# A change to a kernel

A Trainium2 kernel in raw Bass. Each change is traced through the code before it is run; then its result is given, and at the end why.

## The inputs

From the reference program:

~~~python
kernel_name = 'mk_seq_preln_d2_jaxref_r8_0a0efd'
~~~

The reference program's inputs, by name, type and shape:

~~~text
L0_attn_x: float32 [8, 256, 128]
L0_attn_qkv_w: float32 [384, 128]
L0_attn_qkv_b: float32 [384]
L0_attn_out_w: float32 [128, 128]
L0_attn_out_b: float32 [128]
L0_attn_decay_alpha: float32 [16]
L0_ffn_weight: float32 [128, 128]
L0_ffn_aux_weight1: float32 [128, 128]
L0_ffn_aux_weight2: float32 [128, 128]
L0_ffn_bias: float32 [128]
L1_attn_W_q: float32 [128, 128]
L1_attn_W_k: float32 [128, 128]
L1_attn_W_v: float32 [128, 128]
L1_attn_W_o: float32 [128, 128]
L1_attn_W_down_kv: float32 [128, 32]
L1_attn_W_up_k: float32 [32, 128]
L1_attn_W_up_v: float32 [32, 128]
L1_ffn_k0: bool [256, 512]
L1_ffn_k1: bool [512, 512]
L1_ffn_k2: bool [512, 128]
L1_ffn_s0: float32 []
L1_ffn_s1: float32 []
L1_ffn_s2: float32 []
~~~

## The kernel

This version passes the check below. Parts that the changes do not touch are left out, as marked.

~~~python
from contextlib import ExitStack
import concourse.bass as bass
from concourse import mybir
F32 = mybir.dt.float32
F16 = mybir.dt.float16
I32 = mybir.dt.int32
U32 = mybir.dt.uint32
U8 = mybir.dt.uint8
ACT = mybir.ActivationFunctionType
ALU = mybir.AluOpType
P = 128
B, T, D = 8, 256, 128
H, HD = 16, 8
ITEMS = 2 * B
HEADS = ITEMS * H
QT = T // P
HALF = H // 2
FEAT = 512
EPS = 1e-5
LAMBDA = 0.01
NEG_BIG = -3.0e38
SCALE = (HD ** -0.5, D ** -0.5)
PART_ROWS = 2 * HD
# ... lines 24 to 28 left out
SHARED = {"qk": 7, "acc": 7, "att": 7, "proj": 7, "xn": 7, "v": 6, "ft": 6, "f0": 6, "out": 6,
          "h0": 6, "h1": 6, "h2": 6, "h3": 7}
ENDING = {15: {"acc": 4, "att": 0, "proj": 1, "ft": 4, "h0": 6, "h1": 7, "h2": 4, "h3": 6, "out": 7},
          14: {"h2": 1, "h3": 2, "out": 3}}
SLOTS = {
    "qk": (2, 2), "v": (3, 3), "xn": (14, 14), "stats0": (2, 2), "stats1": (3, 3), "mean": (4, 4), "norm": (10, 10),
    "hi": (4, 4), "low": (4, 4), "pool_norm": (8, 8), "pool_ffn": (0, 0), "bias": (12, 12),
    "acc_out": (6, 6), "acc": (8, 8), "acc_out0": (8, 8), "acc_out1": (8, 8), "acc_out2": (9, 9), "att": (10, 10),
    "proj": (12, 12), "f_stats0": (13, 13), "f_stats1": (14, 14), "f_mean": (15, 15), "f_norm": (1, 1),
    "ft": (4, 4), "f0": (6, 6), "f0_add": (8, 8), "low_in": (5, 5), "h0": (7, 7), "low0": (8, 8), "h1": (11, 11),
    "low1": (12, 12), "h2_out": (1, 1), "low2": (2, 2), "h3_out": (6, 6), "low3": (7, 7), "out": (10, 10),
}
ORDER = [HALF * r + 2 * j + e for r in range(2) for e in range(2) for j in range(4)]
def layer_of(item):
    return item // B
def has(item):
    return 0 <= item < ITEMS
def has0(item):
# ... lines 47 to 54 stand in the diff
    with ExitStack() as ctx:
        program(nc, ctx, a)
def program(nc, ctx, a):
    def sb(name, shape, dt=F32):
        return ctx.enter_context(nc.sbuf_tensor(name, shape, dt))
    def sem(name):
        return ctx.enter_context(nc.semaphore(name))
    def need(eng, semaphore, value):
        if value > 0:
            eng.wait_ge(semaphore, value)
    x_sb = sb("x_sb", [P, B * QT, D])
    ident = sb("ident", [P, P])
    w0_raw = sb("w0_raw", [P, 4, D])
# ... lines 68 to 72 left out
    bias0_rows = sb("bias0_rows", [3, D])
    bias0_cols = sb("bias0_cols", [P, 3])
# ... lines 75 to 84 left out
    w0_t = sb("w0_t", [P, 4, D])
# ... lines 86 to 88 left out
    wa_t = sb("wa_t", [P, D])
    w_eff = sb("w_eff", [P, 3, D])
    bias_row = sb("bias_row", [1, D])
    bias_bc = sb("bias_bc", [P, D])
    bq_s = sb("bq_s", [P, 2])
    ones_row = sb("ones_row", [1, P])
    eps_c = sb("eps_c", [P, QT])
    mhalf = sb("mhalf", [P, QT])
# ... lines 97 to 102 stand in the diff
    toe_abs = sb("toe_abs", [P, 3 * P])
    adist = sb("adist", [P, H, 3 * P])
    decay = sb("decay", [P, 3 * P])
    w_ff0 = sb("w_ff0", [P, FEAT], F16)
    w_ff1 = sb("w_ff1", [P, 4, FEAT], F16)
    w_ff2 = sb("w_ff2", [P, 4, D], F16)
    stack = sb("stack", [P, 2, 2, H, T], F16)
    vpad = sb("vpad", [P, 2, QT, H, 32])
    scored = sb("scored", [P, RING, QT, T])
    probs = sb("probs", [P, RING, QT, T])
# ... lines 113 to 115 left out
    xf = sb("xf", [P, 2, T])
    parts = sb("parts", [P, 2, 2, T], F16)
    stats = sb("stats", [P, QT, 6])
    mv = sb("mv", [P, QT, 2])
    vpe = sb("vpe", [P, 2 * QT])
    negmean = sb("negmean", [P, QT])
    rstd = sb("rstd", [P, QT])
    xn = sb("xn", [P, QT, D])
    xn_t = sb("xn_t", [P, 4, T])
    acc_sb = sb("acc_sb", [P, 2 * T])
    rden = sb("rden", [P, 4, 8])
    att = sb("att", [P, QT, D])
    att_t = sb("att_t", [P, T])
# ... lines 129 to 134 left out
    fxn_t = sb("fxn_t", [P, T])
    fth = sb("fth", [P, T])
    fx16 = sb("fx16", [P, 2, T], F16)
    fr = sb("fr", [P, 2, 2 * T])
    fh = sb("fh", [P, 2, 2, 4, T], F16)
    outb = sb("outb", [P, 2, T])
    bank = [ctx.enter_context(nc.psum_tensor(f"bank{i}", [P, 512], F32)) for i in range(8)]
    ps_score, ps_acc = bank[0:2], bank[ACC_BANK]
    dqk = [nc.dram_tensor(f"dqk{p}", [2, 4, HD, H, T], F16, kind="Internal").ap() for p in range(2)]
    x_d = a["L0_attn_x"].rearrange("b (t p) d -> p (b t) d", p=P)
    out_d = a["out"].rearrange("b (t p) d -> p (b t) d", p=P)
    ld_x0 = sem("ld_x0")
# ... lines 147 to 152 stand in the diff
    ld_bf = sem("ld_bf")
    ld_s = sem("ld_s")
    ld_alpha = sem("ld_alpha")
    bf_zero = sem("bf_zero")
    id_ready = sem("id_ready")
    iota_ready = sem("iota_ready")
    const_ready = sem("const_ready")
    stack_clear = [sem("stack_clear0"), sem("stack_clear1")]
    vpad_zero = sem("vpad_zero")
    w0_ps = sem("w0_ps")
    w0_sb = sem("w0_sb")
    bq_ready = sem("bq_ready")
    wkv_ready = sem("wkv_ready")
    wp_ps = sem("wp_ps")
    wp_sb = sem("wp_sb")
    brow_ready = sem("brow_ready")
    dve_setup = sem("dve_setup")
# ... lines 170 to 176 stand in the diff
    s2_ready = sem("s2_ready")
    wff_ready = sem("wff_ready")
    ln_stats = sem("ln_stats")
    ln_rstd = sem("ln_rstd")
    ln_xn = sem("ln_xn")
    xnt_ps = sem("xnt_ps")
# ... lines 183 to 191 stand in the diff
    score_ps = sem("score_ps")
    max_ready = sem("max_ready")
    shifted = sem("shifted")
    turned = sem("turned")
    probs_ready = sem("probs_ready")
    pv_done = sem("pv_done")
    acc_ready = sem("acc_ready")
    acct_ps = sem("acct_ps")
# ... lines 200 to 221 left out
    def x_item(item):
        b = item % B
        return x_sb[:, b * QT:(b + 1) * QT, :]
    proj = ((w0_t[:, 0, :], w0_t[:, 1, :], w0_t[:, 2, :], w0_t[:, 3, :]),
            (w1_raw[:, 0, :], w_eff[:, 0, :], w_eff[:, 1, :], w1_raw[:, 3, :]))
    last_reader = {}
    def bank_free(pe, bank_index):
        if bank_index in last_reader:
            pe.wait_ge(*last_reader[bank_index])
    def pe_weights(pe, step):
        b = (6, 7, 6)[step]
        ps = bank[b]
        if step == 0:
            pe.wait_ge(wkv_ready, 1)
            bank_free(pe, b)
            pe.transpose(ps[:, 0:D], wkv[:, :], ident[:, :])
            pe.transpose(ps[:, D:2 * D], ffn0_raw[:, 0, :], ident[:, :])
            mm = pe.matmul(ps[0:1, 2 * D:3 * D], bias0_cols[:, 2:3], w0_t[:, 3, :], start=True, stop=True)
        elif step == 1:
            pe.wait_ge(wp_sb, 1)
            bank_free(pe, b)
            pe.matmul(ps[0:32, 0:D], down_raw[:, :], wt2[:, 0, :], start=True, stop=True)
            pe.matmul(ps[:, D:2 * D], ffn0_raw[:, 1, :], wt2[:, 1, :], start=True, stop=True)
            pe.wait_ge(brow_ready, 1)
            mm = pe.matmul(ps[:, 2 * D:3 * D], ones_row[:, :], bias_row[:, :], start=True, stop=True)
        else:
            pe.wait_ge(wp_sb, 2)
            pe.matmul(ps[:, 0:D], down_t[:, :], up_raw[:, 0, :], start=True, stop=True)
            pe.matmul(ps[:, D:2 * D], down_t[:, :], up_raw[:, 1, :], start=True, stop=True)
            mm = pe.matmul(ps[:, 2 * D:3 * D], wa_t[:, :], ffn0_raw[:, 2, :], start=True, stop=True)
        mm.then_inc(wp_ps, 1)
        last_reader[b] = (wp_sb, step + 1)
    def act_weights(act, step):
        ps = bank[(6, 7, 6)[step]]
        act.wait_ge(wp_ps, step + 1)
        if step == 0:
            cp = act.activation(wt2[:, :, :].rearrange("p n d -> p (n d)"), ps[:, 0:2 * D], ACT.Copy)
        elif step == 1:
            act.activation(down_t[:, :], ps[0:32, 0:D], ACT.Copy)
            act.activation(wa_t[:, :], ps[:, D:2 * D], ACT.Copy)
            cp = act.activation(bias_bc[:, :], ps[:, 2 * D:3 * D], ACT.Copy)
        else:
            cp = act.activation(w_eff[:, :, :].rearrange("p n d -> p (n d)"), ps[:, 0:3 * D], ACT.Copy)
# ... lines 265 to 275 stand in the diff
                           stack[0:K_SCORE, par, 1, h, :], start=True, stop=True)
        mm.then_inc(score_ps, 1)
    def pe_turn(pe, c):
        pe.wait_ge(shifted, c + 1)
        need(pe, probs_ready, c + 1 - len(TURN_BANKS))
        out, r = turn_bank(c), c % RING
        for t in range(QT):
            pe.matmul(out[:, :].rearrange("p (k t q) -> p t k q", k=QT, t=QT)[:, t, :, :],
# ... lines 284 to 286 left out
        for k in range(QT):
            for t in range(QT):
                mm = pe.matmul(out[:, k * T + t * P:k * T + (t + 1) * P], scored[:, r, t, k * P:(k + 1) * P],
                               ident[:, :], start=False, stop=True, is_transpose=True, skip_group_check=True)
        mm.then_inc(turned, 1)
    def pe_pv(pe, it, g):
        pe.wait_ge(probs_ready, H * it + 4 * g + 4)
        if g == 0:
            need(pe, acc_ready, it)
            pe.wait_ge(v_sb, it + 1)
        r, e = g // 2, g % 2
        for t in range(QT):
            for j in range(4):
                mm = pe.matmul(ps_acc[32 * j:32 * j + 32, r * T:(r + 1) * T],
                               vpad[:, it % 2, t, HALF * r + 2 * j + e, :], probs[:, (4 * g + j) % RING, t, :],
                               start=(e == 0 and t == 0), stop=(e == 1 and t == 1))
        mm.then_inc(pv_done, 1)
    def pe_transpose_pair(pe, b, src):
        for t in range(QT):
            mm = pe.transpose(bank[b][:, t * P:(t + 1) * P], src[:, t, :], ident[:, :])
        return mm
    def pe_hidden(pe, it, g, tiles):
# ... lines 309 to 316 left out
        for j in tiles:
# ... lines 318 to 320 left out
            for n, (w, v) in enumerate(terms):
                mm = pe.matmul(bank[b][:, j * T:(j + 1) * T], w, v, start=(n == 0), stop=(n == len(terms) - 1))
        if tiles[-1] == 1:
            mm.then_inc(h_ps, 1)
            last_reader[b] = (h_sb, 4 * n1 + g + 1)
    def pe_qk(pe, it):
        b = bank_of("qk", it)
        pe.wait_ge(xnt_sb, it + 1)
        bank_free(pe, b)
        for w in range(2):
# ... lines 331 to 337 stand in the diff
        return mm
    def pe_v(pe, it):
        b = bank_of("v", it)
        bank_free(pe, b)
        pe_token_product(pe, b, xn_t[:, it % 4, :], proj[layer_of(it)][2]).then_inc(v_ps, 1)
        last_reader[b] = (v_sb, it + 1)
    def pe_acc_t(pe, it):
        b = bank_of("acc", it)
        pe.wait_ge(acc_ready, it + 1)
        bank_free(pe, b)
        for blk in range(4):
            mm = pe.transpose(bank[b][:, blk * P:(blk + 1) * P], acc_sb[:, blk * P:(blk + 1) * P], ident[:, :])
        mm.then_inc(acct_ps, 1)
        last_reader[b] = (att_ready, it + 1)
    def pe_att_t(pe, it):
# ... lines 353 to 356 left out
        last_reader[b] = (attt_sb, it + 1)
    def pe_proj(pe, it):
        b = bank_of("proj", it)
        pe.wait_ge(attt_sb, it + 1)
        bank_free(pe, b)
        pe_token_product(pe, b, att_t, proj[layer_of(it)][3]).then_inc(proj_ps, 1)
        last_reader[b] = (x_attended, it + 1)
    def pe_ft(pe, it):
# ... lines 365 to 368 left out
        last_reader[b] = (ft_sb, it + 1)
    def pe_f0(pe, it):
# ... lines 371 to 373 left out
        for t in range(QT):
            out = bank[b][:, t * D:(t + 1) * D]
            pe.matmul(out, fxn_t[:, t * P:(t + 1) * P], w_eff[:, 2, :], start=True, stop=False)
            mm = pe.matmul(out, ones16[:, :], bf16[:, :], start=False, stop=True)
        mm.then_inc(f0_ps, 1)
        last_reader[b] = (f0_tanh, it + 1)
    def pe_out(pe, it):
# ... lines 381 to 383 left out
        for t in range(QT):
            for n, (k, p) in enumerate([(k, p) for k in range(4) for p in range(2)]):
                mm = pe.matmul(bank[b][:, t * D:(t + 1) * D], fh[:, 1, p, k, t * P:(t + 1) * P],
                               w_ff2[:, k, :], start=(n == 0), stop=(n == 7))
        mm.then_inc(h2_ps, 1)
        last_reader[b] = (out_ready, it - B + 1)
    def pe_xn_t(pe, it):
        b = bank_of("xn", it)
        pe.wait_ge(ln_xn, it + 1)
        bank_free(pe, b)
        pe_transpose_pair(pe, b, xn).then_inc(xnt_ps, 1)
        last_reader[b] = (xnt_sb, it + 1)
    def pe_iteration(pe, i):
        a0, f, late = i - 1, i - 2, i - 3
        for s in range(H):
            c = H * i + s
# ... lines 400 to 405 left out
            if s == 0 and has1(late):
                pe_hidden(pe, late, 2, [1])
            if s == at("qk", i) and has(i + 2):
                pe_qk(pe, i + 2)
# ... lines 410 to 413 left out
            if s in (4, 6) and has1(late):
# ... lines 415 to 419 left out
            for g in range(2):
                if s == at(f"h{g}", i) and has1(f):
                    pe_hidden(pe, f, g, [0, 1])
            if s == at("out", i) and has1(late):
                pe_out(pe, late)
            if s == at("att", i) and has(a0):
                pe_att_t(pe, a0)
            if s == at("proj", i) and has(a0):
                pe_proj(pe, a0)
            if s == at("xn", i) and has(i + 3):
# ... lines 430 to 437 stand in the diff
        pe_hidden(pe, a, 2, [1])
        pe_turn(pe, HEADS - 3)
        pe_pv(pe, c, 2)
        pe_turn(pe, HEADS - 2)
        pe_ft(pe, b)
        pe_turn(pe, HEADS - 1)
        pe_hidden(pe, a, 3, [0, 1])
        pe_pv(pe, c, 3)
# ... lines 446 to 467 left out
    def dve_ln_stats(dve, n, tiles):
        if n == 0:
            dve.wait_ge(ld_x0, 16)
        elif n == 1:
            dve.wait_ge(ld_x1, 16)
        elif n == 3:
            dve.wait_ge(ld_x, 16)
        elif layer_of(n) == 1:
            dve.wait_ge(x_ffn0, n - B + 1)
        dve_stats(dve, x_item(n), stats, ln_stats, tiles)
    def dve_ln_mean(dve, n):
        need(dve, ln_xn, n)
        dve_mean(dve, n, stats, mv, ln_stats)
    def dve_max(dve, c):
        it, s = c // H, c % H
        h, r = ORDER[s], c % RING
        if c == H * B:
            dve.wait_ge(tab1_ready, 1)
        dve.wait_ge(score_ps, c + 1)
        need(dve, turned, c + 1 - RING)
        one = layer_of(it) == 1
        tab = decay[:, :] if one else adist[:, h, :]
        for t in range(QT):
            red = dve.tensor_tensor_reduce(
                scored[:, r, t, :], ps_score[s % 2][:, t * T:(t + 1) * T],
                tab[:, (1 - t) * P:(1 - t) * P + T], 1.0, NEG_BIG, ALU.mult if one else ALU.add, ALU.max,
# ... lines 494 to 504 stand in the diff
        if step == 0:
            dve.wait_ge(acct_ps, m + 1)
            den = acc.rearrange("p (b j c) -> p b j c", b=4, c=16)
            dve.reciprocal(rden[:, :, :], den[:, :, :, HD]).then_inc(rden_ready, 1)
            return
        if step == 1:
            dve.wait_ge(rden_ready, m + 1)
            need(dve, attt_ps, m)
        t = step - 1
        num = acc.rearrange("p (r t j c) -> p t r j c", r=2, t=2, c=16)[:, t, :, :, 0:HD]
        rd = rden[:, t:4:2, :].unsqueeze(3).to_broadcast([P, 2, 8, HD])
        tt = dve.tensor_tensor(att[:, t, :].rearrange("p (r j c) -> p r j c", r=2, c=HD), num, rd, ALU.mult)
        if step == 2:
            tt.then_inc(att_ready, 1)
    def dve_residual(dve, m):
# ... lines 520 to 522 left out
        dve.tensor_tensor(x_item(m), bank[bank_of("proj", m)][:, 0:T].rearrange("p (t d) -> p t d", t=QT), x_item(m),
                          ALU.add).then_inc(x_attended, 1)
# ... lines 525 to 527 left out
    def dve_f_mean(dve, f):
        need(dve, f_xn, f)
        dve_mean(dve, f, fstats, fmv, f_stats)
    def dve_out(dve, it):
# ... lines 532 to 535 left out
        dve.scalar_tensor_tensor(out=outb[:, b % 2, :], in0=bank[bank_of("out", it)][:, 0:T], scalar=s_cols[:, 2:3],
                                 in1=x_item(b).rearrange("p t d -> p (t d)"),
                                 op0=ALU.mult, op1=ALU.add).then_inc(out_ready, 1)
    def dve_iteration(dve, i):
        n = i + 3
        for s in range(H):
            dve_max(dve, H * i + s)
            for t in range(QT):
                if s == at(f"stats{t}", i) and has(n):
                    dve_ln_stats(dve, n, [t])
            if s == at("mean", i) and has(n):
                dve_ln_mean(dve, n)
            if s == at("hi", i) and has(i + 2):
                dve_hi(dve, i + 2)
            for step in range(3):
                if s == at(f"acc_out{step}", i) and has(i - 1):
                    dve_attention(dve, i - 1, step)
            if s == at("out", i) and has1(i - 3):
                dve_out(dve, i - 3)
            if s == at("proj", i) and has(i - 1):
                dve_residual(dve, i - 1)
            for t in range(QT):
                if s == at(f"f_stats{t}", i) and has(i - 1):
# ... lines 559 to 564 stand in the diff
            if i == 0 and s == 5:
                dve.wait_ge(ld_bo, 16)
                dve.wait_ge(wp_sb, 1)
                dve.tensor_tensor(bias_row[:, :], bank[6][0:1, 2 * D:3 * D], bo_row[:, :],
                                  ALU.add).then_inc(brow_ready, 1)
    def dve_end(dve):
        a, b, c = ITEMS - 3, ITEMS - 2, ITEMS - 1
        low_hidden(dve, a, 2)
        low_input(dve, b)
        low_hidden(dve, a, 3)
        low_hidden(dve, b, 0)
        for step in range(3):
            dve_attention(dve, c, step)
# ... lines 578 to 589 left out
    def act_hidden(act, it, g):
# ... lines 591 to 594 left out
        need(act, h_lo, n - 1)
        if g in (0, 1):
            need(act, h_ps, 4 * (it - B))
        else:
            need(act, h2_ps, it - B)
        l, b = g // 2, bank_of(f"h{g}", it)
        act.activation(fh[:, l, 0, 2 * (g % 2):2 * (g % 2) + 2, :], bank[b][:, :].rearrange("p (k c) -> p k c", k=2),
                       ACT.Relu, scale=s2_cols[:, l:l + 1])
        act.activation(fr[:, g % 2, :], bank[b][:, :], ACT.Relu, scale=s2_cols[:, l:l + 1]).then_inc(h_sb, 1)
    def act_exp(act, c):
        act.wait_ge(turned, c + 1)
        if c % 4 == 0:
            need(act, pv_done, c // 4 - 1)
        act.activation(probs[:, c % RING, :, :], turn_bank(c)[:, :].rearrange("p (a c) -> p a c", a=2),
# ... lines 609 to 618 stand in the diff
        else:
            act.activation(xf[:, :, :].rearrange("p a c -> p (a c)"), ps[:, :], ACT.Copy).then_inc(qk_out, 1)
    def act_v(act, it):
        act.wait_ge(v_ps, it + 1)
        need(act, pv_done, 4 * (it - 1))
        if it == 0:
            act.wait_ge(const_ready, 2)
        dst = vpad[:, it % 2, :, :, :].rearrange("p t (g e) (f c) -> p (t g) e f c", e=2, f=2)
        src = bank[bank_of("v", it)][:, 0:T].rearrange("p (g e c) -> p g e c", e=2, c=HD)
        for e in range(2):
            cp = act.activation(dst[:, :, e, e, 0:HD], src[:, :, e, :], ACT.Copy)
        cp.then_inc(v_sb, 1)
    def act_acc(act, m):
        act.wait_ge(pv_done, 4 * (m + 1))
        need(act, acct_ps, m)
        act.activation(acc_sb[:, :], ps_acc[:, :], ACT.Copy).then_inc(acc_ready, 1)
    def act_ft(act, f):
        ps = bank[bank_of("ft", f)]
        act.wait_ge(ft_ps, f + 1)
        if layer_of(f) == 0:
            need(act, f0_ps, f)
        else:
            need(act, f_lo, f - B)
            if f == B:
                act.wait_ge(f0_ps, B)
            need(act, h_ps, 4 * (f - B) - 2)
            act.activation(fx16[:, 0, :], ps[:, 0:T], ACT.Copy)
        act.activation(fxn_t[:, :], ps[:, 0:T], ACT.Copy).then_inc(ft_sb, 1)
    def act_att(act, m):
        act.wait_ge(attt_ps, m + 1)
        need(act, proj_ps, m)
        act.activation(att_t[:, :], bank[bank_of("att", m)][:, 0:T], ACT.Copy).then_inc(attt_sb, 1)
    def act_tanh(act, f):
        act.wait_ge(f0_ps, f + 1)
        need(act, x_ffn0, f)
        act.activation(fth[:, :], bank[bank_of("f0", f)][:, 0:T], ACT.Tanh).then_inc(f0_tanh, 1)
    def act_xn(act, n):
        act.wait_ge(xnt_ps, n + 1)
        need(act, v_ps, n - 3)
        act.activation(xn_t[:, n % 4, :], bank[bank_of("xn", n)][:, 0:T], ACT.Copy).then_inc(xnt_sb, 1)
    def act_norm_ffn(act, f):
        act_norm(act, f, fnegmean, frstd, fxn, f_rstd, f_xn, ft_ps)
    def act_norm_attention(act, n):
        act_norm(act, n, negmean, rstd, xn, ln_rstd, ln_xn, xnt_ps)
    def act_norm(act, it, nm, r, out, r_sem, xn_sem, out_sem):
        act.wait_ge(r_sem, 3 * (it + 1))
        need(act, out_sem, it)
        for t in range(QT):
            cp = act.activation(out[:, t, :], x_item(it)[:, t, :], ACT.Identity, bias=nm[:, t:t + 1],
                                scale=r[:, t:t + 1])
        cp.then_inc(xn_sem, 1)
    def act_iteration(act, i):
        for s in range(H):
            c = H * i + s
            if c >= LAG:
                act_exp(act, c - LAG)
            if s == at("h2_out", i) and has1(i - 3):
# ... lines 676 to 678 left out
            if s == at("qk", i) and has(i + 2):
                act_qk(act, i + 2)
# ... lines 681 to 686 left out
            if s == at("h3_out", i) and has1(i - 3):
                act_hidden(act, i - 3, 3)
            if s == at("f0", i) and has0(i - 2):
                act_tanh(act, i - 2)
            for g in range(2):
                if s == at(f"h{g}", i) and has1(i - 2):
                    act_hidden(act, i - 2, g)
            if s == at("att", i) and has(i - 1):
                act_att(act, i - 1)
            if s == at("norm", i) and has(i + 3):
                act_norm_attention(act, i + 3)
# ... lines 698 to 707 stand in the diff
        act_hidden(act, a, 2)
        act_exp(act, HEADS - 3)
        act_norm_ffn(act, b)
        act_exp(act, HEADS - 2)
        act_ft(act, b)
        act_exp(act, HEADS - 1)
        act_hidden(act, a, 3)
        act_acc(act, c)
# ... lines 716 to 724 left out
    def pool_norm(pool, it, m, v, nm, r, st_sem, r_sem, xn_sem):
        pool.wait_ge(st_sem, 4 * (it + 1))
        need(pool, xn_sem, it)
        pool.tensor_tensor(v[:, QT:2 * QT], m[:, :, 0], minus1[:, :], ALU.mult)
        pool.tensor_tensor(v[:, 0:QT], m[:, :, 1], eps_c[:, :], ALU.add).then_inc(r_sem, 1)
        pool.wait_ge(r_sem, 3 * it + 1)
        pool.tensor_tensor(r[:, :], v[:, 0:QT], mhalf[:, :], ALU.pow).then_inc(r_sem, 1)
        pool.wait_ge(r_sem, 3 * it + 2)
        pool.tensor_tensor(nm[:, :], v[:, QT:2 * QT], r[:, :], ALU.mult).then_inc(r_sem, 1)
    def pool_norm_attention(pool, it):
        pool_norm(pool, it, mv, vpe, negmean, rstd, ln_stats, ln_rstd, ln_xn)
    def pool_norm_ffn(pool, f):
        pool_norm(pool, f, fmv, fvpe, fnegmean, frstd, f_stats, f_rstd, f_xn)
    def pool_shift(pool, c):
        r = c % RING
        pool.wait_ge(max_ready, c + 1)
        pool.tensor_scalar(negmax[:, 2 * r:2 * r + 2], mx[:, 2 * r:2 * r + 2], -1.0, None,
                           ALU.mult).then_inc(shifted, 1)
    def low_input(eng, f):
        eng.wait_ge(ft_sb, f + 1)
        eng.tensor_tensor(fx16[:, 1, :], fxn_t[:, :], fx16[:, 0, :], ALU.subtract).then_inc(f_lo, 1)
    def low_hidden(eng, it, g):
        n = 4 * (it - B) + g
        eng.wait_ge(h_sb, n + 1)
        need(eng, h_lo, n)
        l, k = g // 2, 2 * (g % 2)
        eng.tensor_tensor(fh[:, l, 1, k:k + 2, :], fr[:, g % 2, :].rearrange("p (k c) -> p k c", k=2),
                          fh[:, l, 0, k:k + 2, :], ALU.subtract).then_inc(h_lo, 1)
    def pool_bias(pool, it):
        if it == 0:
            pool.wait_ge(wp_sb, 2)
        pool.wait_ge(ln_xn, it + 1)
        pool.tensor_tensor(x_item(it), x_item(it), bias_bc[:, :].unsqueeze(1).to_broadcast([P, QT, D]),
                           ALU.add).then_inc(x_biased, 1)
    def pool_iteration(pool, i):
        f, late, n = i - 2, i - 3, i + 3
        for s in range(H):
            pool_shift(pool, H * i + s)
            if s == at("pool_ffn", i) and has(f):
                pool_norm_ffn(pool, f)
            if s == at("low2", i) and has1(late):
                low_hidden(pool, late, 2)
            if s == at("low", i) and has(i + 2):
                low_qk(pool, i + 2)
            if s == at("low_in", i) and has1(f):
# ... lines 770 to 775 stand in the diff
                pool.wait_ge(f0_tanh, f + 1)
                pool.tensor_tensor(x_item(f), x_item(f), fth[:, :].rearrange("p (t d) -> p t d", t=QT),
                                   ALU.add).then_inc(x_ffn0, 1)
            for g in range(2):
                if s == at(f"low{g}", i) and has1(f):
                    low_hidden(pool, f, g)
            if s == at("bias", i):
# ... lines 783 to 805 stand in the diff
    def sp_out(sp, it):
        b = it - B
        sp.wait_ge(out_ready, b + 1)
        sp.dma_start(out_d[:, b * QT:(b + 1) * QT, :],
                     outb[:, b % 2, :].rearrange("p (t d) -> p t d", t=QT)).then_inc(out_stored[b % 2], 16)
    def clear(eng, par, w):
        eng.memset(stack[0:K_SCORE, par, w, :, :].rearrange("p h t -> p (h t)").bitcast(U32),
                   0).then_inc(stack_clear[par], 1)
    block = ctx.enter_context(nc.Block())
# ... lines 815 to 826 stand in the diff
            sp.dma_start(w1_raw[:, n, :], a[name]).then_inc(ld_w1, 16)
        for n, name in enumerate(("L0_ffn_weight", "L0_ffn_aux_weight1", "L0_ffn_aux_weight2")):
            sp.dma_start(ffn0_raw[:, n, :], a[name]).then_inc(ld_w1, 16)
        sp.dma_start(down_raw[:, :], a["L1_attn_W_down_kv"]).then_inc(ld_w1, 16)
        sp.dma_start(up_raw[:, 0, :], a["L1_attn_W_up_k"]).then_inc(ld_w1, 16)
        sp.dma_start(up_raw[:, 1, :], a["L1_attn_W_up_v"]).then_inc(ld_w1, 16)
        sp.dma_start(bo_row[:, :], a["L0_attn_out_b"].rearrange("(o n) -> o n", o=1)).then_inc(ld_bo, 16)
        sp.wait_ge(bf_zero, 1)
        for r in (0, 32, 64):
            sp.dma_start(bf_rows[r:r + 1, :], a["L0_ffn_bias"].rearrange("(o n) -> o n", o=1)).then_inc(ld_bf, 16)
        sp_bounce(sp, 1)
        for i in range(ITEMS):
            if has(i + 1):
                sp_stack(sp, i + 1)
            if i == 0:
                for n in range(3):
                    sp.dma_start(s_cols[:, n:n + 1], a[f"L1_ffn_s{n}"].partition_broadcast(P)).then_inc(ld_s, 16)
                for lo, hi, name in ((0, 2, "L1_ffn_k0"), (2, 6, "L1_ffn_k1")):
                    sp.dma_start(bool_raw[:, lo * FEAT:hi * FEAT].rearrange("p (n f) -> p n f", f=FEAT),
                                 a[name].rearrange("(n p) f -> p n f", p=P)).then_inc(ld_bool, 16)
                sp.dma_start(bool_raw[:, 6 * FEAT:6 * FEAT + 4 * D].rearrange("p (n f) -> p n f", n=4),
                             a["L1_ffn_k2"].rearrange("(n p) f -> p n f", p=P)).then_inc(ld_bool, 16)
            if has(i + 2):
                sp_bounce(sp, i + 2)
            if has1(i - 3):
                sp_out(sp, i - 3)
        for it in range(ITEMS - 3, ITEMS):
            sp_out(sp, it)
        for p in range(2):
            sp.wait_ge(out_stored[p], 16 * B // 2)
    @block.gpsimd
    def _(pool):
        pool.memset(ident[:, :], 0.0).then_inc(id_ready, 1)
        pool.wait_ge(id_ready, 1)
        pool.affine_select(out=ident[:, :], in_=ident[:, :], compare_op=ALU.not_equal, fill=1.0, base=0,
                           pattern=[[-1, P]], channel_multiplier=1).then_inc(id_ready, 1)
        pool.wait_ge(id_ready, 2)
        pool.tensor_copy(ident16[:, :], ident[:, :]).then_inc(id_ready, 1)
        pool.iota(toe_i[:, :], [[-1, 3 * P]], base=P, channel_multiplier=1).then_inc(iota_ready, 1)
        pool.memset(eps_c[:, :], EPS)
        pool.memset(mhalf[:, :], -0.5)
        pool.memset(minus1[:, :], -1.0)
# ... lines 869 to 876 stand in the diff
            ms = pool.memset(vpad[:, :, :, :, :].rearrange("p a t (g e) c -> p (a t g) e c", e=2)
                             [:, :, e, 16 * e + HD:16 * e + HD + 1], 1.0)
        ms.then_inc(const_ready, 1)
        pool_norm_attention(pool, 1)
# ... lines 881 to 887 stand in the diff
        pool_norm_ffn(pool, ITEMS - 1)
    @block.vector
    def _(dve):
        done = [0]
        def step(ins):
# ... lines 893 to 915 stand in the diff
        step(dve.tensor_scalar(al_tmp[:, 1, :], al_tmp[:, 0, :], -1.0, None, ALU.mult))
# ... lines 917 to 927 stand in the diff
            if i == 0:
                dve.wait_ge(ld_bf, 48)
                step(dve.tensor_copy(bf_hi[:, :], bf_rows[:, :]))
                step(dve.tensor_tensor(bf_rest[:, :], bf_rows[:, :], bf_hi[:, :], ALU.subtract))
                step(dve.tensor_copy(bf_lo[:, :], bf_rest[:, :]))
                step(dve.tensor_tensor(bf_last[:, :], bf_rest[:, :], bf_lo[:, :], ALU.subtract))
                step(dve.tensor_copy(bf16[:, :], bf_hi[:, :]))
                dve.tensor_copy(bf16[32:33, :], bf_lo[32:33, :])
                dve.tensor_copy(bf16[64:65, :], bf_last[64:65, :]).then_inc(bf_ready, 1)
            if i == 3:
                dve.wait_ge(tab1_exp, 1)
                dve.tensor_scalar(decay[:, :], decay[:, :], SCALE[1], None, ALU.mult).then_inc(tab1_ready, 1)
                dve.wait_ge(ld_s, 48)
                dve.tensor_scalar(s2_cols[:, :], s_cols[:, :], 2.0, None, ALU.mult).then_inc(s2_ready, 1)
            if i == 4:
                dve.wait_ge(ld_bool, 48)
                dve.tensor_tensor(w_ff0[:, :], bool_raw[:, 0:FEAT], bool_raw[:, FEAT:2 * FEAT],
                                  ALU.subtract).then_inc(wff_ready, 1)
            if i == 5:
                dve.wait_ge(wff_ready, 1)
                dve.tensor_scalar(w_ff0[:, :], w_ff0[:, :], 2.0, None, ALU.mult).then_inc(wff_ready, 1)
                dve.tensor_scalar(w_ff2[:, :, :].rearrange("p n f -> p (n f)"),
                                  bool_raw[:, 6 * FEAT:6 * FEAT + 4 * D], 2.0, -1.0, ALU.mult,
                                  ALU.add).then_inc(wff_ready, 1)
            if 5 <= i < 9:
                k = i - 5
                dve.tensor_scalar(w_ff1[:, k, :], bool_raw[:, (2 + k) * FEAT:(3 + k) * FEAT], 2.0, -1.0,
                                  ALU.mult, ALU.add).then_inc(wff_ready, 1)
# ... lines 956 to 995 stand in the diff
                pe.wait_ge(bf_ready, 1)
            if i == B + 1:
                pe.wait_ge(wff_ready, 7)
        pe_end(pe)
_INS = ['L0_attn_x', 'L0_attn_qkv_w', 'L0_attn_qkv_b', 'L0_attn_out_w', 'L0_attn_out_b', 'L0_attn_decay_alpha',
        'L0_ffn_weight', 'L0_ffn_aux_weight1', 'L0_ffn_aux_weight2', 'L0_ffn_bias', 'L1_attn_W_q', 'L1_attn_W_k',
        'L1_attn_W_v', 'L1_attn_W_o', 'L1_attn_W_down_kv', 'L1_attn_W_up_k', 'L1_attn_W_up_v', 'L1_ffn_k0',
        'L1_ffn_k1', 'L1_ffn_k2', 'L1_ffn_s0', 'L1_ffn_s1', 'L1_ffn_s2']
# ... lines 1004 to 1020 left out
~~~

## The check

Each version is built for the chip and then run in the instruction-level simulator with its race detector on. The run must end, and the outputs must be finite and agree with the reference within bounds. A version can fail by a data race, a semaphore race, a deadlock, NaN or inf, wrong values, a read of memory that it has not written, or a refusal by the build. The simulator fills memory that was never written with NaN and refuses most reads of bytes that still belong to an earlier tile.

## Change 1, to the kernel above

~~~diff
--- before.py
+++ after.py
@@ -47,8 +47,9 @@
     return has(item) and layer_of(item) == 0
 def has1(item):
     return has(item) and layer_of(item) == 1
+FIRST = {"qk": 9, "hi": 11, "low": 11, "stats0": 6, "stats1": 7, "mean": 8, "norm": 11}
 def at(step, i):
-    return SLOTS[step][has1(i)]
+    return FIRST.get(step, SLOTS[step][0]) if i == 0 else SLOTS[step][has1(i)]
 def bank_of(step, item):
     return ENDING.get(item, SHARED).get(step, SHARED[step])
 def build(nc, a):
@@ -97,6 +98,7 @@
     minus1 = sb("minus1", [P, QT])
     al = sb("al", [P, H])
     al_tmp = sb("al_tmp", [P, 4, H])
+    al_warm = sb("al_warm", [P, H])
     toe_i = sb("toe_i", [P, 3 * P], I32)
     toe = sb("toe", [P, 3 * P])
     toe_neg = sb("toe_neg", [P, 3 * P])
@@ -147,6 +149,7 @@
     ld_x1 = sem("ld_x1")
     ld_x = sem("ld_x")
     ld_w0 = sem("ld_w0")
+    ld_wv = sem("ld_wv")
     ld_w1 = sem("ld_w1")
     ld_bool = sem("ld_bool")
     ld_bo = sem("ld_bo")
@@ -170,7 +173,6 @@
     al_abs = sem("al_abs")
     softplus = sem("softplus")
     adist_ready = sem("adist_ready")
-    toe_ready = sem("toe_ready")
     bf_ready = sem("bf_ready")
     tab1_exp = sem("tab1_exp")
     tab1_ready = sem("tab1_ready")
@@ -183,9 +185,17 @@
     xnt_sb = sem("xnt_sb")
     qk_ps = sem("qk_ps")
     qk_out = sem("qk_out")
+    wv_ps = sem("wv_ps")
+    q0_ps = sem("q0_ps")
+    k0_ps = sem("k0_ps")
+    q0_sb = sem("q0_sb")
+    q0_hi = sem("q0_hi")
+    q0_lo = sem("q0_lo")
+    k0_sb = sem("k0_sb")
     hi_ready = sem("hi_ready")
     lo_ready = sem("lo_ready")
     bounced = sem("bounced")
+    ld_first = [sem("ld_first0"), sem("ld_first1")]
     ld_stack = [sem("ld_stack0"), sem("ld_stack1")]
     v_ps = sem("v_ps")
     v_sb = sem("v_sb")
@@ -265,11 +275,15 @@
         cp.then_inc(wp_sb, 1)
     def turn_bank(c):
         return bank[TURN_BANKS[c % len(TURN_BANKS)]]
+    def stack_loads(item):
+        return 32 * (item // 2 + item % 2)
     def pe_scores(pe, c):
         it, s = c // H, c % H
         h, par = ORDER[s], it % 2
-        if s == 0:
-            pe.wait_ge(ld_stack[par], 32 * (it // 2 + 1))
+        if it == 0 and s % HALF == 0:
+            pe.wait_ge(ld_first[s // HALF], 32)
+        if it > 0 and s == 0:
+            pe.wait_ge(ld_stack[par], stack_loads(it))
         need(pe, max_ready, c - 1)
         for t in range(QT):
             mm = pe.matmul(ps_score[s % 2][:, t * T:(t + 1) * T], stack[0:K_SCORE, par, 0, h, t * P:(t + 1) * P],
@@ -331,7 +345,7 @@
             mm = pe.matmul(bank[b][:, w * T:(w + 1) * T], proj[layer_of(it)][w], xn_t[:, it % 4, :],
                            start=True, stop=True)
         mm.then_inc(qk_ps, 1)
-        last_reader[b] = (qk_out, it + 1)
+        last_reader[b] = (qk_out, it)
     def pe_token_product(pe, b, lhs_t, weight):
         for t in range(QT):
             mm = pe.matmul(bank[b][:, t * D:(t + 1) * D], lhs_t[:, t * P:(t + 1) * P], weight, start=True, stop=True)
@@ -430,8 +444,10 @@
                 pe_xn_t(pe, i + 3)
             if s == 15 and has1(f):
                 pe_hidden(pe, f, 2, [0])
-            if i == 0 and s in (4, 6, 8):
-                pe_weights(pe, s // 2 - 2)
+            if i == 0 and s == 6:
+                pe_xn_t(pe, 2)
+            if i == 0 and s in (4, 8, 12):
+                pe_weights(pe, s // 4 - 1)
     def pe_end(pe):
         a, b, c = ITEMS - 3, ITEMS - 2, ITEMS - 1
         pe_turn(pe, HEADS - 4)
@@ -494,11 +510,11 @@
                 mx[:, 2 * r + t:2 * r + t + 1])
         red.then_inc(max_ready, 1)
     def dve_hi(dve, n):
-        dve.wait_ge(qk_out, n + 1)
-        need(dve, bounced, 128 * n)
+        dve.wait_ge(qk_out, n)
+        dve.wait_ge(bounced, 128 * n)
         dve.tensor_copy(parts[:, 0, :, :], xf[:, :, :]).then_inc(hi_ready, 1)
     def low_qk(eng, n):
-        eng.wait_ge(hi_ready, n + 1)
+        eng.wait_ge(hi_ready, n)
         eng.tensor_tensor(parts[:, 1, :, :], xf[:, :, :], parts[:, 0, :, :], ALU.subtract).then_inc(lo_ready, 1)
     def dve_attention(dve, m, step):
         acc = bank[bank_of("acc", m)][:, :]
@@ -559,6 +575,10 @@
                     dve_f_stats(dve, i - 1, [t])
             if s == at("f_mean", i) and has(i - 1):
                 dve_f_mean(dve, i - 1)
+            if i == 0 and s == 1:
+                dve_ln_stats(dve, 2, range(QT))
+            if i == 0 and s == 2:
+                dve_ln_mean(dve, 2)
             if i == 0 and s == 3:
                 dve.wait_ge(ld_w1, 160)
                 dve.tensor_tensor(wkv[:, :], w1_raw[:, 1, :], w1_raw[:, 2, :], ALU.add).then_inc(wkv_ready, 1)
@@ -609,10 +629,10 @@
                        ACT.Exp).then_inc(probs_ready, 1)
     def act_qk(act, n):
         ps = bank[bank_of("qk", n)]
-        act.wait_ge(qk_ps, n + 1)
+        act.wait_ge(qk_ps, n)
         need(act, lo_ready, n)
         if layer_of(n) == 0:
-            if n == 0:
+            if n == 1:
                 act.wait_ge(bq_ready, 1)
             act.activation(xf[:, 0, :], ps[:, 0:T], ACT.Identity, bias=bq_s[:, 0:1], scale=SCALE[0])
             act.activation(xf[:, 1, :], ps[:, T:2 * T], ACT.Identity, bias=bq_s[:, 1:2]).then_inc(qk_out, 1)
@@ -698,10 +718,13 @@
             if s == at("xn", i) and has(i + 3):
                 act_xn(act, i + 3)
             if i == 2 and s == 7:
-                act.wait_ge(toe_ready, 1)
                 act.activation(decay[:, :], toe_abs[:, :], ACT.Exp, scale=-LAMBDA).then_inc(tab1_exp, 1)
-            if i == 0 and s in (4, 6, 8):
-                act_weights(act, s // 2 - 2)
+            if i == 0 and s == 5:
+                act_norm_attention(act, 2)
+            if i == 0 and s == 6:
+                act_xn(act, 2)
+            if i == 0 and s in (4, 8, 12):
+                act_weights(act, s // 4 - 1)
     def act_end(act):
         a, b, c = ITEMS - 3, ITEMS - 2, ITEMS - 1
         act_exp(act, HEADS - 4)
@@ -770,6 +793,8 @@
                 low_input(pool, f)
             if s == at("low3", i) and has1(late):
                 low_hidden(pool, late, 3)
+            if i == 0 and s == 3:
+                pool_norm_attention(pool, 2)
             if s == at("pool_norm", i) and has(n):
                 pool_norm_attention(pool, n)
             if s == at("f0_add", i) and has0(f):
@@ -783,23 +808,33 @@
                 for m in (range(4) if i == 0 else [n]):
                     if has0(m):
                         pool_bias(pool, m)
-    def bounce(eng, n, w):
-        for a_ in range(2):
-            for b_ in range(2):
-                eng.dma_start(dqk[n % 2][w, 2 * a_ + b_].rearrange("d h t -> h d t"),
-                              parts[:, a_ if w else b_, w, :]).then_inc(bounced, 16)
+    def bounce(eng, n, w, halves):
+        for p in halves:
+            for copy in range(2):
+                row = 2 * p + copy if w else 2 * copy + p
+                eng.dma_start(dqk[n % 2][w, row].rearrange("d h t -> h d t"), parts[:, p, w, :]).then_inc(bounced, 16)
     def sp_bounce(sp, n):
         sp.wait_ge(lo_ready, n + 1)
-        need(sp, ld_stack[n % 2], 32 * (n // 2))
-        bounce(sp, n, 0)
-        if n > 0:
-            bounce(sp, n, 1)
+        if n == 2:
+            for half in range(2):
+                sp.wait_ge(ld_first[half], 32)
+        elif n > 2:
+            sp.wait_ge(ld_stack[n % 2], stack_loads(n - 2))
+        for w in range(2):
+            bounce(sp, n, w, (0, 1))
     def sp_stack(sp, n):
         par = n % 2
         sp.wait_ge(bounced, 128 * (n + 1))
         need(sp, score_ps, H * (n - 1))
         if n < 2:
             sp.wait_ge(stack_clear[par], 2)
+        if n == 0:
+            for half in range(2):
+                hs = slice(HALF * half, HALF * (half + 1))
+                for w in range(2):
+                    sp.dma_start(stack[0:2 * PART_ROWS, 0, w, hs, :],
+                                 dqk[0][w][:, :, hs, :].rearrange("r d h t -> (r d) h t")).then_inc(ld_first[half], 16)
+            return
         for w in range(2):
             sp.dma_start(stack[0:2 * PART_ROWS, par, w, :, :],
                          dqk[par][w].rearrange("r d h t -> (r d) h t")).then_inc(ld_stack[par], 16)
@@ -815,12 +850,12 @@
     @block.sync
     def _(sp):
         sp.dma_start(x_sb[:, 0:QT, :], x_d[:, 0:QT, :]).then_inc(ld_x0, 16)
-        sp.dma_start(w0_raw[:, 0:3, :], a["L0_attn_qkv_w"].rearrange("(n p) d -> p n d", p=P)).then_inc(ld_w0, 16)
-        sp.dma_start(w0_raw[:, 3, :], a["L0_attn_out_w"]).then_inc(ld_w0, 16)
-        sp.dma_start(bias0_rows[:, :], a["L0_attn_qkv_b"].rearrange("(n p) -> n p", p=P)).then_inc(ld_w0, 16)
         sp.dma_start(al[:, :], a["L0_attn_decay_alpha"].partition_broadcast(P)).then_inc(ld_alpha, 16)
         sp.dma_start(x_sb[:, QT:3 * QT, :], x_d[:, QT:3 * QT, :]).then_inc(ld_x1, 16)
-        sp_bounce(sp, 0)
+        sp.wait_ge(q0_hi, 1)
+        bounce(sp, 0, 0, (0,))
+        sp.wait_ge(q0_lo, 1)
+        bounce(sp, 0, 0, (1,))
         sp_stack(sp, 0)
         sp.dma_start(x_sb[:, 3 * QT:, :], x_d[:, 3 * QT:, :]).then_inc(ld_x, 16)
         for n, name in enumerate(("L1_attn_W_q", "L1_attn_W_k", "L1_attn_W_v", "L1_attn_W_o")):
@@ -869,8 +904,10 @@
         pool.memset(ones16[:, :], 1.0)
         pool.memset(ones_row[:, :], 1.0).then_inc(const_ready, 1)
         pool.memset(bf_rows[:, :], 0.0).then_inc(bf_zero, 1)
-        pool.wait_ge(const_ready, 1)
-        pool_norm_attention(pool, 0)
+        pool.wait_ge(ln_rstd, 1)
+        pool.tensor_tensor(rstd[:, :], vpe[:, 0:QT], mhalf[:, :], ALU.pow).then_inc(ln_rstd, 2)
+        clear(pool, 0, 0)
+        clear(pool, 0, 1)
         pool.memset(vpad[:, :, :, :, :], 0.0).then_inc(vpad_zero, 1)
         pool.wait_ge(vpad_zero, 1)
         for e in range(2):
@@ -881,7 +918,6 @@
         clear(pool, 1, 0)
         clear(pool, 1, 1)
         low_qk(pool, 1)
-        pool_norm_attention(pool, 2)
         for i in range(ITEMS):
             pool_iteration(pool, i)
         pool_norm_ffn(pool, ITEMS - 2)
@@ -893,23 +929,34 @@
             done[0] += 1
             ins.then_inc(dve_setup, 1)
             dve.wait_ge(dve_setup, done[0])
-        clear(dve, 0, 0)
-        clear(dve, 0, 1)
         dve_ln_stats(dve, 0, range(QT))
         dve_ln_mean(dve, 0)
+        dve.wait_ge(ln_stats, 4)
+        dve.tensor_scalar(vpe[:, 0:QT], mv[:, :, 1], EPS, None, ALU.add).then_inc(ln_rstd, 1)
         dve.wait_ge(ld_alpha, 16)
         step(dve.tensor_scalar(al_tmp[:, 0, :], al[:, :], -1.0, None, ALU.mult))
         dve.tensor_tensor(al_tmp[:, 1, :], al[:, :], al_tmp[:, 0, :], ALU.max).then_inc(al_abs, 1)
+        dve.wait_ge(ln_rstd, 3)
+        for t in range(QT):
+            norm = dve.tensor_scalar(xn[:, t, :], x_sb[:, t, :], mv[:, t, 0:1], rstd[:, t:t + 1], ALU.subtract, ALU.mult)
+        norm.then_inc(ln_xn, 1)
         dve.wait_ge(w0_sb, 1)
         dve.tensor_scalar(bq_s[:, 0:1], bias0_cols[:, 0:1], SCALE[0], None, ALU.mult)
         dve.tensor_copy(bq_s[:, 1:2], bias0_cols[:, 1:2]).then_inc(bq_ready, 1)
+        dve.wait_ge(q0_ps, 1)
+        dve.tensor_scalar(xf[:, 0, :], bank[7][:, 0:T], bias0_cols[:, 0:1], SCALE[0], ALU.add, ALU.mult).then_inc(q0_sb, 1)
+        dve.wait_ge(q0_sb, 1)
+        dve.tensor_copy(parts[:, 0, 0, :], xf[:, 0, :]).then_inc(q0_hi, 1)
+        dve.wait_ge(q0_hi, 1)
+        dve.tensor_tensor(parts[:, 1, 0, :], xf[:, 0, :], parts[:, 0, 0, :], ALU.subtract).then_inc(q0_lo, 1)
+        dve.wait_ge(k0_sb, 2)
+        dve.tensor_tensor(parts[:, 1, 1, :], xf[:, 1, :], parts[:, 0, 1, :], ALU.subtract).then_inc(lo_ready, 1)
         dve.wait_ge(iota_ready, 1)
         step(dve.tensor_copy(toe[:, :], toe_i[:, :]))
         step(dve.tensor_scalar(toe_neg[:, :], toe[:, :], -1.0, None, ALU.mult))
-        dve.tensor_tensor(toe_abs[:, :], toe[:, :], toe_neg[:, :], ALU.max).then_inc(toe_ready, 1)
-        dve_hi(dve, 0)
-        low_qk(dve, 0)
-        dve.wait_ge(toe_ready, 1)
+        step(dve.tensor_tensor(toe_abs[:, :], toe[:, :], toe_neg[:, :], ALU.max))
+        dve_ln_stats(dve, 1, range(QT))
+        dve_ln_mean(dve, 1)
         dve.wait_ge(softplus, 2)
         step(dve.scalar_tensor_tensor(out=al_tmp[:, 0, :], in0=al[:, :], scalar=0.0, in1=al_tmp[:, 3, :],
                                       op0=ALU.max, op1=ALU.add))
@@ -917,11 +964,7 @@
         for h in ORDER:
             ts = dve.tensor_scalar(adist[:, h, :], toe_abs[:, :], al_tmp[:, 1, h:h + 1], None, ALU.mult)
         ts.then_inc(adist_ready, 1)
-        dve_ln_stats(dve, 1, range(QT))
-        dve_ln_mean(dve, 1)
         dve_hi(dve, 1)
-        dve_ln_stats(dve, 2, range(QT))
-        dve_ln_mean(dve, 2)
         dve.wait_ge(adist_ready, 1)
         for i in range(ITEMS):
             dve_iteration(dve, i)
@@ -956,40 +999,57 @@
         dve_end(dve)
     @block.scalar
     def _(act):
+        act.dma_start(w0_raw[:, 0:2, :], a["L0_attn_qkv_w"][0:2 * P, :].rearrange("(n p) d -> p n d", p=P)).then_inc(ld_w0, 16)
+        act.dma_start(bias0_rows[:, :], a["L0_attn_qkv_b"].rearrange("(n p) -> n p", p=P)).then_inc(ld_w0, 16)
+        act.dma_start(w0_raw[:, 2, :], a["L0_attn_qkv_w"][2 * P:3 * P, :]).then_inc(ld_wv, 16)
+        act.dma_start(w0_raw[:, 3, :], a["L0_attn_out_w"]).then_inc(ld_wv, 16)
         act.wait_ge(w0_ps, 1)
         act.activation(bias0_cols[:, :], bank[7][:, 0:3], ACT.Copy)
-        act.activation(w0_t[:, :, :].rearrange("p n d -> p (n d)"), bank[6][:, :], ACT.Copy).then_inc(w0_sb, 1)
-        act_norm_attention(act, 0)
+        act.activation(w0_t[:, 0:2, :].rearrange("p n d -> p (n d)"), bank[6][:, 0:2 * D], ACT.Copy).then_inc(w0_sb, 1)
         act_xn(act, 0)
-        act_qk(act, 0)
+        act.wait_ge(wv_ps, 1)
+        act.activation(w0_t[:, 2:4, :].rearrange("p n d -> p (n d)"), bank[4][:, 0:2 * D], ACT.Copy).then_inc(w0_sb, 1)
+        act.wait_ge(k0_ps, 1)
+        act.activation(xf[:, 1, :], bank[6][:, 0:T], ACT.Identity, bias=bias0_cols[:, 1:2]).then_inc(k0_sb, 1)
+        act.activation(parts[:, 0, 1, :], bank[6][:, 0:T], ACT.Identity, bias=bias0_cols[:, 1:2]).then_inc(k0_sb, 1)
+        act.wait_ge(k0_sb, 2)
+        bounce(act, 0, 1, (0,))
         act.wait_ge(lo_ready, 1)
-        bounce(act, 0, 1)
+        bounce(act, 0, 1, (1,))
         act.wait_ge(al_abs, 1)
         act.activation(al_tmp[:, 2, :], al_tmp[:, 1, :], ACT.Exp, scale=-1.0).then_inc(softplus, 1)
         act.wait_ge(softplus, 1)
         act.activation(al_tmp[:, 3, :], al_tmp[:, 2, :], ACT.Ln, bias=1.0).then_inc(softplus, 1)
+        act.activation(al_warm[:, :], al_tmp[:, 2, :], ACT.Exp)
         act_norm_attention(act, 1)
         act_xn(act, 1)
         act_qk(act, 1)
-        act_norm_attention(act, 2)
-        act_xn(act, 2)
         for i in range(ITEMS):
             act_iteration(act, i)
         act_end(act)
     @block.tensor
     def _(pe):
-        pe.wait_ge(ld_w0, 48)
         pe.wait_ge(id_ready, 2)
-        for n in range(4):
+        for n in range(8):
+            pe.transpose(bank[0][:, 0:P], ident[:, :], ident[:, :])
+        pe.wait_ge(ld_w0, 32)
+        for n in range(2):
             pe.transpose(bank[6][:, n * D:(n + 1) * D], w0_raw[:, n, :], ident[:, :])
         pe.transpose(bank[7][:, 0:3], bias0_rows[:, :], ident[0:3, 0:3]).then_inc(w0_ps, 1)
         last_reader[6] = last_reader[7] = (w0_sb, 1)
-        pe.wait_ge(id_ready, 3)
         pe_xn_t(pe, 0)
-        pe_qk(pe, 0)
+        pe.wait_ge(ld_wv, 32)
+        for n in range(2):
+            mm = pe.transpose(bank[4][:, n * D:(n + 1) * D], w0_raw[:, 2 + n, :], ident[:, :])
+        mm.then_inc(wv_ps, 1)
+        pe.wait_ge(xnt_sb, 1)
+        pe.matmul(bank[7][:, 0:T], proj[0][0], xn_t[:, 0, :], start=True, stop=True).then_inc(q0_ps, 1)
+        pe.matmul(bank[6][:, 0:T], proj[0][1], xn_t[:, 0, :], start=True, stop=True).then_inc(k0_ps, 1)
+        last_reader[6], last_reader[7] = (k0_sb, 2), (q0_sb, 1)
         pe_xn_t(pe, 1)
         pe_qk(pe, 1)
-        pe_xn_t(pe, 2)
+        pe.wait_ge(w0_sb, 2)
+        pe.wait_ge(id_ready, 3)
         for i in range(ITEMS):
             pe_iteration(pe, i)
             if i == 1:
~~~

### Trace

**Step 1, hunks in order.**
- `FIRST`/`at`: iteration 0 slots for qk, hi, low, stats, mean, norm.
- New `al_warm`; new `ld_wv`, `wv_ps`, `q0_*`, `k0_*`, `ld_first`; `toe_ready` removed.
- `pe_scores`: item 0 waits on `ld_first`, later items on `stack_loads`.
- `qk_out` and `hi_ready` thresholds drop by one.
- Iteration 0: item 2's stats, norm and transpose move inside; `pe_weights` at s=4, 8, 12.
- `bounce`, `sp_bounce`, `sp_stack`: halves.
- SP: weight loads move to the scalar queue.
- Pool: `const_ready` wait and item 0's norm replaced by one `pow`; par 0 clears arrive.
- DVE: item 0's eps add, xn, q path and k remainder.
- ACT and PE: prologues rebuilt on banks 0, 4, 6, 7.

**Step 2, stack counts.** `32 * (item // 2 + item % 2)` gives item 1: 32, item 2: 32, item 3: 64, item 15: 256. Item 0 no longer increments `ld_stack[0]`, so item 2's two loads bring it to 32; item 15 is the eighth odd item, 256. `sp_bounce(2)` waits both `ld_first` at 32; `sp_bounce(3)` waits `ld_stack[1]` at 32; `sp_bounce(4)` waits `ld_stack[0]` at 32. ORDER puts heads 0 to 7 in s=0..7, matching `hs`. The counts agree.

**Step 3, bounce rows.** For w=0, `row = 2 * copy + p` with source p; the old code had row 2a+b with source b. For w=1, row 2p+copy with source p; the old had 2a+b with source a. Same mapping. Item 0 is 2+2 copies on SP and 2+2 on ACT, eight times 16, so 128. Can item 1's increments stand in for item 0's? `dve_hi(1)` waits `bounced` 128 before item 1's parts exist, so no.

**Step 4, item 0's q and k.** PE's `pe_xn_t(0)` waits `last_reader[7]`, which is `(w0_sb, 1)`, so banks 6 and 7 are evacuated and `w0_t[:, 0:2]` is written. Then `pe.wait_ge(xnt_sb, 1)` frees bank 7 before the q matmul. DVE reads bank 7 after `q0_ps`, ACT reads bank 6 after `k0_ps`. `parts[:, 0, 1, :]` is the f16 form of the value in `xf[:, 1, :]`, and DVE subtracts after `k0_sb` 2. (q+b)*SCALE equals the old scaled form. `pe_xn_t(1)` waits `q0_sb` 1 and `pe_weights(0)` sits behind bank 6's latest reader. Bank 4 is read before `w0_sb` 2, which PE awaits before the loop. Bank 0 warm-ups have no reader and PE writes land in order. No conflict here.

**Step 5, thresholds.** `act_qk(1)` makes `qk_out` 1; `dve_hi(1)` waits 1; `low_qk(1)` waits `hi_ready` 1 and brings `lo_ready` from 1 to 2. Item 15: `qk_out` 15, `lo_ready` 16. `pe_qk` records `(qk_out, it)`, consistent.

**Step 6, iteration 0 for a cycle.** DVE s=2 `dve_ln_mean(2)` needs `ln_xn` 2, from ACT before its loop. Pool s=3 needs `ln_stats` 12, DVE s=1 and 2. ACT s=5 needs `ln_rstd` 9; PE s=6 needs `ln_xn` 3; ACT s=6 needs `xnt_ps` 3. Weights step 1 at s=8 needs `brow_ready`, DVE s=5, which needs `wp_sb` 1 from ACT s=4. qk(2) at s=9 waits `wp_sb` 2 for bank 7. Stats 3 at s=6, mean 8, pool norm 8, norm 11, xn 14, bias 12 follow one another. Does bank 6 get overwritten before DVE reads the bias row? Step 2 waits `wp_sb` 2, and step 1 stood behind `brow_ready`. Nothing circular appears in the printed lines; lines 400 to 405 and 410 to 413 are left out.

**Step 7, removed `toe_ready`.** ACT's `decay` exp at i=2 reads `toe_abs`. DVE's `step` waits for it, and ACT has already waited through `turned`, `shifted` and `max_ready`, all later on DVE. Ordered.

**Step 8, removed `const_ready` wait on Pool.** The old lines were `pool.wait_ge(const_ready, 1)` then `pool_norm_attention(pool, 0)`. That wait stood behind the memsets of `eps_c`, `mhalf`, `minus1`, `ones16`, `ones_row`. The new lines:
`pool.wait_ge(ln_rstd, 1)`
`pool.tensor_tensor(rstd[:, :], vpe[:, 0:QT], mhalf[:, :], ALU.pow).then_inc(ln_rstd, 2)`
The eps became an immediate, but `mhalf` is still read. Its writer, `pool.memset(mhalf[:, :], -0.5)`, carries no increment. Who orders it? `ln_rstd` 1 comes from DVE, which waited only for `ld_x0` and its own `ln_stats`; DVE has waited on nothing of Pool by then. Pool's last own wait before is `id_ready` 2, issued ahead of the memset. `const_ready` 1 and `bf_zero` 1 fire later, but Pool waits on neither before the `pow`. So the write and the read are joined only by Pool's issue order.

Is issue order enough? On the GPSIMD page the Trainium skill says consecutive Pool instructions are not a barrier between cores and that completion gates only what waits on the semaphore; its stated stale case is partitions written by a different core. Here both use the same 128 partitions, so silicon would probably read -0.5. The check judges ordering, though, and this kernel waits on its own semaphore for same-partition Pool dependences: `id_ready` between memset and `affine_select`, `r_sem` three deep in `pool_norm`, `vpad_zero`. The edge is missing; four memsets lie between, which is time and not a wait.

**Step 9, neighbouring Pool accesses.** `vpe[:, 0:QT]` is covered by `ln_rstd` 1. Item 1's norm reads `eps_c` and `minus1` after `vpad_zero` 1, a later Pool completion, so those are ordered. `ln_rstd` reaches 1+2=3, then 4, 5, 6, matching `3 * it + 1`. Par 0 clears give `stack_clear[0]` 2 before `sp_stack(0)`.

**Step 10, remaining places.** `ld_w0` 32 and `ld_wv` 32 each match two loads. `mv` is rewritten only after `ln_xn` 1. `al_warm` reads `al_tmp[:, 2, :]` after `softplus` 1 and is read by nobody. The xn `tensor_scalar` has two fp32 pointer scalars, which is legal.

**Step 11, weighing.** Counts, banks and the order of waits hold. One dependence is left open: the `mhalf` memset against the `pow`, on every schedule, at the start of the run. The forecast is a reported race on `mhalf`. The doubt is whether the detector accepts Pool's own program order for same-partition accesses; if it does, values are right and the version passes.

Verdict before the run: it fails with a data race (chance of passing: 40 in 100).

### Result

The version failed with a data race.

~~~text
RaceCondition: Single-core race (core 0)
READ(mhalf) without proper synchronization with prior op WRITE(mhalf) which is Pool instruction #11, but this READ is only synchronized with Pool instructions through #7.
Prior Instruction I-328 :  PL Memset out=[dt.float32@mhalf_set:[[2, 128], [1, 2]]] mode=Const constant=3204448256 
Current Instruction I-334 :  PL TensorTensor out=[dt.float32@rstd_set:[[2, 128], [1, 2]]] in=[dt.float32@vpe_set:[[4, 128], [1, 2]], dt.float32@mhalf_set:[[2, 128], [1, 2]]] op=AluOpType.pow  update:S[ln_rstd]+=2
~~~

## Trying a fix

Step 8 found it: the message's WRITE, Pool instruction #11 (I-328), is the `mhalf` memset, and its READ (I-334) is the new `pow`, synchronized only through #7. The repair must restore `pool.wait_ge(const_ready, 1)`; step 9's `vpad_zero` wait already covers `eps_c` and `minus1`.

~~~diff
--- before.py
+++ after.py
@@ -905,4 +905,5 @@
         pool.memset(ones_row[:, :], 1.0).then_inc(const_ready, 1)
         pool.memset(bf_rows[:, :], 0.0).then_inc(bf_zero, 1)
+        pool.wait_ge(const_ready, 1)
         pool.wait_ge(ln_rstd, 1)
         pool.tensor_tensor(rstd[:, :], vpe[:, 0:QT], mhalf[:, :], ALU.pow).then_inc(ln_rstd, 2)
~~~

The increment on the `ones_row` memset follows the `mhalf` memset on Pool, and the same wait covered `mhalf` before the change. The second `const_ready` increment comes later on Pool, so the wait of 1 cannot block or race. No count or space changes. The remaining risk is a second fault hidden by the first, such as reuse of `stats` in iteration 0, whose helpers are left out; the printed waits make that unlikely. Chance of passing: 84 in 100.

The patched version passed the check.

The run confirms that one wait closes the reported race and that the check finds no second fault behind it; the patched version was not run on a chip. The try says that the repair must restore this wait, but that is too strong: a Pool wait for `bf_zero` 1 before the `pow` would order the `mhalf` memset as well. The patch cures the fault. It gives up only the chance for Pool to start the `pow` before the `ones_row` memset completes, and keeps the rest of the change. The check asks for no other edit.

## Why change 1 failed

The rule that decides is the checker's: a Pool read needs a wait or an explicit drain behind the Pool write, and Pool issue order is not enough. Before the change `pool.wait_ge(const_ready, 1)` protected `mhalf`. By the Trainium skill's GPSIMD page each core takes instructions in turn and completion needs all eight, so that wait gives a real order. The page warns of another core's partitions; here each core reads what it wrote, so harm on a chip is unclear.

The trace in hindsight. Step 8 decided it, for the right cause and pair. One detail there is false: "`r_sem` three deep in `pool_norm`". `pool_norm` makes three increments of `r_sem`, but Pool waits on it twice, at `3 * it + 1` and `3 * it + 2`. Step 7's "all later on DVE" is also wrong in detail: `turned` is raised by PE and `shifted` by Pool, and only `max_ready` comes from DVE; the ordering still holds, because `turned` follows `shifted` and `shifted` follows `max_ready`.

The recounted figures hold: `bounced` 128, `stack_loads` 32, 32, 64 and 256, `ln_rstd` 3 then 4, 5, 6, `lo_ready` 16, four memsets between the pair.

The first result settles step 11's doubt: the checker does not accept Pool program order for same-partition accesses. Step 6 places item 3's stats at s=6, but only `stats0` stands there; `stats1` is at s=7, before the mean at 8, so its conclusion is unchanged. Step 6 leaned on left-out lines and said so; its assumption that each item gives four `ln_stats` increments also rests on unprinted helpers. The patched version ran to the end and passed, which agrees with its finding of no cycle.

To carry over. When a Pool prologue wait is deleted because one constant became an immediate, list every other constant that the following Pool instruction still reads, and find a wait behind each one's memset; Pool issue order does not satisfy this checker.
